# A change to a kernel

A Trainium2 kernel in raw Bass. Each change is traced through the code before it is run; then its result is given, and at the end why.

## The inputs

The reference program's inputs, by name, type and shape:

~~~text
x: float32 [4, 512, 512]
ctx_2048: float32 [4, 512, 512]
L0_ffn_attn_norm_w: float32 [512]
L0_ffn_q_w: float32 [2048, 512]
L0_ffn_k_w: float32 [512, 512]
L0_ffn_v_w: float32 [512, 512]
L0_ffn_o_w: float32 [512, 2048]
L0_ffn_q_norm_w: float32 [128]
L0_ffn_k_norm_w: float32 [128]
L0_ffn_ffn_norm_w: float32 [512]
L0_ffn_gate_w: float32 [8, 512]
L0_ffn_wg: float32 [8, 352, 512]
L0_ffn_wu: float32 [8, 352, 512]
L0_ffn_wd: float32 [8, 512, 352]
~~~

## The kernel

This version passes the check below. Parts that the changes do not touch are left out, as marked.

~~~python
import concourse.bass as bass
from concourse import mybir
from contextlib import ExitStack
F32 = mybir.dt.float32
F32R = mybir.dt.float32r
BF16 = mybir.dt.bfloat16
U32 = mybir.dt.uint32
I32 = mybir.dt.int32
ALU = mybir.AluOpType
ACT = mybir.ActivationFunctionType
AX = mybir.AxisListType
B, S, D = 4, 512, 512
P = 128
NT = B * S // P
TT = S // P
KC = D // P
HD = 128
HQ, HKV = 16, 4
G = HQ // HKV
E, I = 8, 352
IC = -(-I // P)
IP = IC * P
CH = 512
# ... lines 24 to 32 left out
    def __init__(self, engine, sem, base=0):
        self.engine, self.sem, self.base, self.n = engine, sem, base, 0
# ... lines 35 to 42 left out
def rsqrt(nc, chain, out, x, t, u):
    chain(nc.vector.tensor_scalar(u.bitcast(U32), x.bitcast(U32), 1, None, ALU.logical_shift_right))
    chain(nc.vector.tensor_scalar(out.bitcast(I32), u.bitcast(I32), -1.0, RSQRT_MAGIC, ALU.mult, ALU.add))
    for _ in range(3):
# ... lines 47 to 49 left out
def build(nc, x, ctxT, w_attn, wqkvo, qn, kn, cos, sin, w_ffn, gate, wexp, ident_d, mask_d, dispf_d, disph_d, out):
    with ExitStack() as ctx:
# ... lines 52 to 55 left out
        wcolf, extra = ctx.enter_context(nc.sbuf_tensor("wcolf", [P, KC], F32)), ctx.enter_context(nc.sbuf_tensor("extra", [P, NT, 3], F32))
        last_acc = ctx.enter_context(nc.sbuf_tensor("last_acc", [P, TT, D], F32))
        x2_saved, hid_added = ctx.enter_context(nc.semaphore("x2_saved")), ctx.enter_context(nc.semaphore("hid_added"))
        mixer(nc, x, ctxT, w_attn, wqkvo, wexp, wx_dram, qn, kn, cos, sin, w_ffn, gate, ident_d, mask_d, ident, logits, wcolf, extra, last_acc, x2_saved, hid_added,
# ... lines 60 to 76 left out
FILL = {(0, 1): (('u', 4),),
        (0, 2): (('q', 0),),
        (0, 3): (('kv', 0), ('q', 1)),
        (1, 1): (('kv', 1),),
        (1, 2): (('q', 2),),
        (1, 3): (('kv', 2),),
        (2, 1): (('q', 3),),
        (2, 2): (('kv', 3),),
# ... lines 85 to 88 left out
FRONT = ({(0, 1): (('cm', 0), ('cs', 0)),
# ... lines 90 to 127 left out
SPLIT_Q = {(2, 1): (('wq', 0), ('wq', 1), ('wq', 2)),
           (3, 1): (('wq', 3), ('wq', 4), ('wq', 5))}
SPLIT_O = {(0, 1): (('wo', 0),),
           (1, 1): (('wo', 1), ('wo', 2), ('wo', 3))}
SPLIT_E = [(0, 2), (0, 3), (1, 1), (1, 2), (1, 3), (2, 1), (2, 2), (2, 3), (3, 1), (3, 2)]
FIRST_E = 5
GU = 2 * I
ECOLS = KC * GU + IC * D
PIECES = [(k * GU + u * I, I, k) for k in range(KC) for u in range(2)] + [(KC * GU + n * IP, IP, None) for n in range(IC * D // IP)]
NPIECE = E * len(PIECES)
RING_E = 2
# ... lines 139 to 142 left out
RING_W = 3
RAW = ([("q", j, c) for j in range(3) for c in range(6)] + [("o", 0, c) for c in range(G)] + [("q", 3, c) for c in range(6)]
       + [("o", j, c) for j in range(1, HKV) for c in range(G)])
NRAW = len(RAW)
# ... lines 147 to 151 left out
def units(it, h, place):
# ... lines 153 to 169 left out
    if it >= FIRST_E and slot in SPLIT_E:
        m = (it - FIRST_E) * len(SPLIT_E) + SPLIT_E.index(slot)
        if m < NPIECE:
            yield "ew", m
def mixer(nc, x, ctxT, w_attn, wqkvo, wexp, wx_dram, qn, kn, cos, sin, w_ffn, gate_d, ident_d, mask_d, ident, logits, wcolf, extra, last_acc,
          x2_saved, hid_added, row_dram, out):
    with ExitStack() as ctx:
        def sb(name, shape, dt=F32):
            return ctx.enter_context(nc.sbuf_tensor(name, shape, dt))
        def sem(name):
            return ctx.enter_context(nc.semaphore(name))
# ... lines 181 to 189 left out
        tab = {(n, f): sb(f"tab_{n}_{f}", [P, TT, HD]) for n in "qk" for f in "cs"}
# ... lines 191 to 193 left out
        w = [sb(f"w_{n}", [P, NCH, CH], F32R) for n in ("hi", "lo")]
        raw = [sb(f"stage{i}", [P, CH], F32R) for i in range(RING_W)]
        stage = [t[:, :].bitcast(F32) for t in raw]
        ehi = [sb(f"ehi{i}", [P, IP], F32R) for i in range(RING_E)]
        hT = [sb(f"hT_{n}", [P, KC, S], F32R) for n in ("hi", "lo")]
        rot = [sb(f"rot{i}", [P, R]) for i in range(2)]
        r = sb("r", [P, TT, R])
        qT = [sb(f"qT_{n}", [P, G, S], F32R) for n in ("hi", "lo")]
        kT = [[sb(f"kT{i}_{n}", [P, S], F32R) for n in ("hi", "lo")] for i in range(2)]
        v = [sb(f"v{i}", [P, TT, HD]) for i in range(LAG + 1)]
        prob = [sb(f"prob{i}", [P, sum(KEYS)]) for i in range(LAG + 1)]
        pT = sb("pT", [P, sum(QS)])
        aT = [sb(f"aT_{n}", [P, RING_A, S], F32R) for n in ("hi", "lo")]
        ssum, rn = sb("ssum", [P, TT, G + 1]), sb("rn", [P, TT, G + 1])
        n1, n2, n15 = (sb(n, [P, TT * (G + 1)]) for n in ("n1", "n2", "n15"))
        nscale = [sb(f"nscale{i}", [P, TT, G]) for i in range(2)]
        bias, total, rtotal = sb("bias", [P, G * TT]), sb("total", [P, G * TT]), sb("rtotal", [P, G * TT])
        NB = KC * TT
        cb = sb("cb", [P, KC, S])
        camax, camaxall, cinv, cscale = (sb(n, [P, NB]) for n in ("camax", "camaxall", "cinv", "cscale"))
        xw = [sb(f"xw{i}", [P, D]) for i in range(2)]
        xm = sb("xm", [P, D])
        xT = sb("xT", [P, KC, P])
        amax_all, ainv_all, ascale_all = (sb(n, [P, TT, KC]) for n in ("amax_all", "ainv_all", "ascale_all"))
        cmx, cmb = sb("cmx", [NB, 1]), sb("cmb", [NB, P])
        first_rows = [xw[0][:, :], xw[1][:, :], prob[0][:, 0:D], prob[0][:, D:2 * D]]
        stats, mv = sb("stats", [P, TT, 6]), sb("mv", [P, TT, 2])
        stats2, mv2 = sb("stats2", [P, TT, 6]), sb("mv2", [P, TT, 2])
        var, rstd, nmr, t1, t2 = (sb(n, [P, TT]) for n in ("var", "rstd", "nmr", "t1", "t2"))
        var2, rstd2, nmr2, ms = (sb(n, [P, TT]) for n in ("var2", "rstd2", "nmr2", "msq"))
        amax, ainv, ascale = ([sb(f"{n}{i}", [P, KC]) for i in range(2)] for n in ("amax", "ainv", "ascale"))
        rms_in, rms = sb("rms_in", [P, TT]), extra[:, :, 0]
        tables_at = prob[1]
        cos_sb, sin_sb = tables_at[:, 0:TT * H], tables_at[:, TT * H:2 * TT * H]
        hrow = {"q": tables_at[:, 4 * HD:5 * HD], "k": tables_at[:, 5 * HD:6 * HD]}
        wneg = {"q": tables_at[:, 6 * HD:6 * HD + H], "k": tables_at[:, 6 * HD + H:7 * HD]}
        zero = tables_at[:, 7 * HD:7 * HD + H]
        bank = [ctx.enter_context(nc.psum_tensor(f"bank{i}", [P, S], F32)) for i in range(8)]
        AUX, SC, PT, PV = 2, 3, 5, 7
        TR = (PT, PT + 1, AUX, PT, AUX)
        FIRST_T, FIRST_P = (PT, PT + 1, AUX, PV), (0, 1, SC, SC + 1)
        const_in, table_in, table_step = sem("const_in"), sem("table_in"), sem("table_step")
        stage_in = [sem(f"stage_in{i}") for i in range(RING_W)]
        wq_in, wkv_in, wo_in = ([sem(f"{n}{i}") for i in range(2)] for n in ("wq_in", "wkv_in", "wo_in"))
        q_saved, kv_saved, o_saved = ([sem(f"{n}{i}") for i in range(2)] for n in ("q_saved", "kv_saved", "o_saved"))
        ehi_saved, elo_saved = [sem(f"ehi_saved{i}") for i in range(RING_E)], [sem(f"elo_saved{i}") for i in range(RING_W)]
        exp_hi, exp_lo = sem("exp_hi"), sem("exp_lo")
        wqkv_hi, wqkv_lo, wo_hi, wo_lo = sem("wqkv_hi"), sem("wqkv_lo"), sem("wo_hi"), sem("wo_lo")
        projq, projkv = sem("projq"), sem("projkv")
        q_squared, kv_squared = sem("q_squared"), sem("kv_squared")
        q_rotated, kv_rotated, rope_added, k_ready = sem("q_rotated"), sem("kv_rotated"), sem("rope_added"), sem("k_ready")
        qk_tr, qk_hi, qk_lo = sem("qk_tr"), sem("qk_hi"), sem("qk_lo")
        scored, biased, exp_done, inverted = sem("scored"), sem("biased"), sem("exp_done"), sem("inverted")
        prob_ready, prob3_ready, norm_seed, norm_done, pool_own = (sem(n) for n in ("prob_ready", "prob3_ready", "norm_seed", "norm_done", "pool_own"))
        pt_tr, pt_copied, pv_step = sem("pt_tr"), sem("pt_copied"), sem("pv_step")
        at_hi, at_lo, o_done, o_added = sem("at_hi"), sem("at_lo"), sem("o_done"), sem("o_added")
        dve_own = sem("dve_own")
        x_in, c_in = [sem(f"x_in{t}") for t in range(TT)], [sem(f"c_in{k}") for k in range(KC)]
        camax_done, callmax_done, cinv_ready, cv_ready, cr_ready, cd_ready = (sem(n) for n in (
            "camax_done", "callmax_done", "cinv_ready", "cv_ready", "cr_ready", "cd_ready"))
        norm1_ready, xhat_ready, ainv_ready, xv_ready, xr_ready, xd_ready = (sem(n) for n in (
            "norm1_ready", "xhat_ready", "ainv_ready", "xv_ready", "xr_ready", "xd_ready"))
        xt_done, xT_ready, xp_done, x1_ready, norm2_ready, r2_ready = (sem(n) for n in (
            "xt_done", "xT_ready", "xp_done", "x1_ready", "norm2_ready", "r2_ready"))
        acc_ready, ht_done, hhi_ready, hlo_ready, x1_saved = (sem(n) for n in (
            "acc_ready", "ht_done", "hhi_ready", "hlo_ready", "x1_saved"))
        squared, rms_ready, rt_done, tok_ready, rl_done, lg_ready, gate_ready = (sem(n) for n in (
            "squared", "rms_ready", "rt_done", "tok_ready", "rl_done", "lg_ready", "gate_ready"))
        cm_turned, cm_row, cm_spread, cm_back, first_added = (sem(n) for n in ("cm_turned", "cm_row", "cm_spread", "cm_back", "first_added"))
        first_saved = [sem(f"first_saved{i}") for i in range(2)]
        block = ctx.enter_context(nc.Block())
        def wqkv(j, i):
            return aT[i] if j == 0 else w[i]
        def wq(j, i, k):
            return wqkv(j, i)[:, k, :]
        def wkv(j, i, k):
            return wqkv(j, i)[:, KC + k // 2, (k % 2) * 2 * HD:(k % 2 + 1) * 2 * HD]
        def q_bank(j, t):
            return bank[0] if j else bank[(0, SC)[t % 2]]
        def kv_bank(j, t):
            return bank[1] if j else bank[(1, SC + 1)[t % 2]]
        def tr_bank(f, t):
            return bank[AUX] if f else bank[FIRST_T[t]]
        def wo(i, h):
# ... lines 278 to 283 left out
        def _(sp):
# ... lines 285 to 297 left out
            def load_raw(n):
                kind, j, c = RAW[n]
                if n >= RING_W:
                    old, oj, oc = RAW[n - RING_W]
# ... lines 302 to 305 left out
                sp.dma_start(stage[n % RING_W], wqkvo[j, c if kind == "q" else QKV + c, :, :]).then_inc(stage_in[n % RING_W], 16)
            def load_exp(m):
                n = NRAW + m
                if m < RING_W:
                    sp.wait_ge(wo_lo, NIT - RING_W + m + 1)
                else:
                    sp.wait_ge(elo_saved[n % RING_W], 16 * ((m - RING_W) // RING_W + 1))
                e, (at, cols, _) = m // len(PIECES), PIECES[m % len(PIECES)]
                sp.dma_start(stage[n % RING_W][:, 0:cols], wexp[e, :, at:at + cols]).then_inc(stage_in[n % RING_W], 16)
            def save_exp(m):
                e, (at, cols, _) = m // len(PIECES), PIECES[m % len(PIECES)]
                sp.wait_ge(exp_hi, m + 1)
                sp.dma_start(wx_dram[e, 0, :, at:at + cols], ehi[m % RING_E][:, 0:cols].bitcast(F32)).then_inc(ehi_saved[m % RING_E], 16)
                sp.wait_ge(exp_lo, m + 1)
                sp.dma_start(wx_dram[e, 1, :, at:at + cols], stage[(NRAW + m) % RING_W][:, 0:cols]).then_inc(elo_saved[(NRAW + m) % RING_W], 16)
            def save_split(g, lo, hi, saved):
                for i in range(2):
                    sp.dma_start(ws_dram[g, i, :, lo * CH:hi * CH], (wqkv(g, i) if hi <= QKV else w[i])[:, lo:hi, :].rearrange("p c n -> p (c n)").bitcast(F32)).then_inc(saved[i], 16)
            def load_split(g, lo, hi, saved, landed):
                for i in range(2):
                    sp.wait_ge(saved[i], 16 * HKV if lo >= QKV else 16 * (HKV - 1))
                    if g == 0 and hi <= QKV:
                        sp.wait_ge(first_saved[i], 32)
                    sp.dma_start(w[i][:, lo:hi, :].rearrange("p c n -> p (c n)").bitcast(F32), ws_dram[g, i, :, lo * CH:hi * CH]).then_inc(landed[i], 16)
# ... lines 330 to 354 left out
            for n in range(RING_W):
                load_raw(n)
            for dst, src in ((mask_sb[:, :], mask_d), (wcolf[:, :], w_ffn), (gate[:, :, :], gate_d)):
                sp.dma_start(dst, src).then_inc(table_in, 16)
            for n in range(RING_W, QKV):
# ... lines 360 to 366 left out
            for it in range(NIT):
# ... lines 368 to 386 left out
                for h in range(G):
                    for place in range(1, 4):
                        for kind, m in units(it, h, place):
                            if kind == "ew":
                                save_exp(m)
                                if m + RING_W < NPIECE:
                                    load_exp(m + RING_W)
# ... lines 394 to 397 left out
                        if (h, place) == (2, 1) and 2 <= it <= HKV:
                            save_o(it - 1)
                        if (h, place) == (2, 1) and HKV <= it + 2 < NIT:
                            load_q(it + 2)
                        if (h, place) == (2, 2) and HKV <= it + 2 < NIT:
                            load_kv(it + 2)
                if it >= HKV:
                    load_o(it)
                if it == FIRST_E - 1:
                    for m in range(RING_W):
                        load_exp(m)
            save_x2(B - 1)
            sp.wait_ge(x1_saved, 16 * TT * B)
            for i in range(RING_E):
                sp.wait_ge(ehi_saved[i], 16 * ((NPIECE - i + RING_E - 1) // RING_E))
            for i in range(RING_W):
                sp.wait_ge(elo_saved[i], 16 * ((NPIECE - (i - NRAW) % RING_W + RING_W - 1) // RING_W))
        @block.gpsimd
        def _(pool):
            def column_maxima(f):
                pool.wait_ge(camax_done, KC * (f + 1))
                nc.gpsimd.partition_all_reduce(camaxall[:, :], camax[:, :], P, bass.bass_isa.ReduceOp.max).then_inc(callmax_done, 1)
            def add_hidden(b):
                pool.wait_ge(x1_saved, 16 * TT * (b + 1))
                pool.wait_ge(o_added, TT * HKV * (b + 1))
                pool.dma_start(out[b * S:(b + 1) * S, :].rearrange("(t p) d -> p t d", p=P), acc[b % RING_X][:, :, :], accum_op=ALU.add).then_inc(hid_added, 16)
            def add_rope(j, t):
                if j == 0:
                    pool.wait_ge(kv_rotated, t + 1)
                    nc.gpsimd.tensor_tensor(r[:, t, G * HD:R], r[:, t, G * HD:R], rot[t % 2][:, G * HD:R], ALU.add).then_inc(rope_added, 1)
                    return
                pool.wait_ge(kv_rotated, TT * j + t + 1)
                nc.gpsimd.tensor_tensor(r[:, t, :], r[:, t, :], rot[t % 2][:, :], ALU.add).then_inc(rope_added, 1)
# ... lines 431 to 436 stand in the diff
                pool.wait_ge(norm_seed, j + 1)
                for i in range(3):
                    own.chain(nc.gpsimd.tensor_tensor(n1[:, :], y, y, ALU.mult))
                    own.chain(nc.gpsimd.tensor_tensor(n2[:, :], n1[:, :], half, ALU.mult))
                    own.chain(nc.gpsimd.tensor_tensor(n1[:, :], n15[:, :], n2[:, :], ALU.subtract))
                    if i < 2:
                        own.chain(nc.gpsimd.tensor_tensor(y, y, n1[:, :], ALU.mult))
                nc.gpsimd.tensor_tensor(y, y, n1[:, :], ALU.mult).then_inc(norm_done, 1)
                assert own.n == NEWTON_STEPS
            def normalise(it, h, q):
                pool.wait_ge(inverted, 16 * it + 4 * h + q + 1)
                p = prob[(G * it + h) % (LAG + 1)][:, P_AT[q]:P_AT[q] + KEYS[q]]
                nc.gpsimd.tensor_tensor(p, p, rtotal[:, 4 * h + q:4 * h + q + 1].broadcast_to([P, KEYS[q]]), ALU.mult).then_inc(prob_ready, 1)
            def tables():
                pool.wait_ge(table_in, 16 * 3)
                pool.wait_ge(const_in, 16 * 6)
                pool.wait_ge(cr_ready, KC)
                nc.gpsimd.tensor_copy(mask[:, :], mask_sb[:, :])
                nc.gpsimd.memset(zero, 0.0).then_inc(table_step, 1)
                pool.wait_ge(table_step, 1)
                for n in "qk":
                    nc.gpsimd.tensor_tensor(wneg[n], zero, hrow[n][:, H:HD], ALU.subtract).then_inc(table_step, 1)
                pool.wait_ge(table_step, 3)
                c3, s3 = cos_sb.rearrange("p (t h) -> p t h", h=H), sin_sb.rearrange("p (t h) -> p t h", h=H)
                for n in "qk":
                    for a in range(2):
                        sl = slice(a * H, (a + 1) * H)
                        other = hrow[n][:, 0:H] if a else wneg[n]
                        nc.gpsimd.tensor_tensor(tab[n, "c"][:, :, sl], c3, hrow[n][:, sl].unsqueeze(1).broadcast_to([P, TT, H]), ALU.mult).then_inc(table_step, 1)
                        nc.gpsimd.tensor_tensor(tab[n, "s"][:, :, sl], s3, other.unsqueeze(1).broadcast_to([P, TT, H]), ALU.mult).then_inc(table_step, 1)
            nc.gpsimd.memset(n15[:, :], 1.5).then_inc(pool_own, 1)
            tables()
            for t in range(TT):
                add_first(t)
            for t in range(TT):
# ... lines 472 to 478 stand in the diff
                    normalise(it, h, 0)
                    normalise(it, h, 1)
                    for kind, i in units(it, h, 1):
                        if kind in work:
                            work[kind](i)
                    normalise(it, h, 2)
                    for place in (2, 3):
                        for kind, i in units(it, h, place):
                            if kind in work:
                                work[kind](i)
        @block.tensor
        def _(pe):
            def transposes_x(f, t, after=None):
                n = TT * f + t
                pe.wait_ge(xd_ready, n + 1)
                if f and t in (0, 3):
                    pe.wait_ge(qk_lo, (G + 1) * (HKV * (f - 1) + (2 if t == 0 else 3)))
                if f and t:
                    pe.wait_ge(x1_ready, n)
                for k in range(KC):
                    last = nc.tensor.transpose(tr_bank(f, t)[:, k * P:(k + 1) * P], (xw[t % 2] if f else first_rows[t])[:, k * P:(k + 1) * P], ident[:, :])
                last.then_inc(xt_done, 1)
            def product_x(f, t):
                n = TT * f + t
                pe.wait_ge(xT_ready, n + 1)
                pe.wait_ge(cd_ready, KC * (f + 1))
                for k in range(KC):
                    last = nc.tensor.matmul(bank[AUX][:, :], xT[:, k, :], cb[:, k, :], start=(k == 0), stop=(k == KC - 1))
                last.then_inc(xp_done, 1)
            def first_maxima():
                pe.wait_ge(camax_done, KC)
                nc.tensor.transpose(bank[PV][0:NB, 0:P], camax[:, :], ident[:, :]).then_inc(cm_turned, 1)
                pe.wait_ge(cm_spread, 1)
# ... lines 512 to 560 left out
            def project(j, t, kv):
# ... lines 562 to 564 left out
                elif t == 0 and not kv:
                    pe.wait_ge(hlo_ready, TT * (b + 1))
                if t == 0 and j < HKV:
                    pe.wait_ge(wqkv_lo, QKV * j + (QKV if kv else KC))
                elif t == 0:
                    for i in range(2):
                        pe.wait_ge(wkv_in[i] if kv else wq_in[i], 16 * (j - HKV + 1))
                need(pe, kv_rotated if kv else q_rotated, TT * j + t if j else t - 1)
                if t == 0:
                    need(pe, o_added, TT * (j - 2))
                if j == 0 and not kv:
                    pe.wait_ge(x1_ready, TT)
                o = kv_bank(j, t)[:, 0:2 * HD] if kv else q_bank(j, t)[:, :]
                for k in range(KC):
                    for n, (a, c) in enumerate(SPLITS):
                        last = nc.tensor.matmul(o, hT[a][:, k, t * P:(t + 1) * P], wkv(j, c, k) if kv else wq(j, c, k),
                                                start=(k == 0 and n == 0), stop=(k == KC - 1 and n == 2))
                last.then_inc(projkv if kv else projq, 1)
# ... lines 583 to 629 left out
            def output(o, t):
# ... lines 631 to 641 left out
                for h in range(G):
                    for n, (a, c) in enumerate(SPLITS):
                        last = nc.tensor.matmul(bank[t % 2][:, :], aT[a][:, (G * o + h) % RING_A, t * P:(t + 1) * P], wo(c, h),
# ... lines 645 to 659 left out
            for it in range(NIT):
                b, g = divmod(it, HKV)
                work = {"q": lambda t: project(it + 1, t, False), "kv": lambda t: project(it + 1, t, True), "o": lambda t: output(it - 1, t),
# ... lines 663 to 665 left out
                def fill(h, place):
                    for kind, i in units(it, h, place):
                        if kind in work:
                            work[kind](i)
# ... lines 670 to 710 left out
        def _(act):
# ... lines 712 to 746 left out
            def dequantise_ctx(f, k):
                act.wait_ge(cr_ready, KC * f + k + 1)
                for n in range(TT):
                    sl = slice(n * P, (n + 1) * P)
                    last = nc.scalar.activation(cb[:, k, sl], cb[:, k, sl], ACT.Copy, scale=cscale[:, k * TT + n:k * TT + n + 1])
                last.then_inc(cd_ready, 1)
            def hidden(f, t):
                act.wait_ge(norm2_ready, f + 1)
                act.wait_ge(x1_saved, 16 * TT * (f + 1))
                nc.scalar.activation(acc[f % RING_X][:, t, :], acc[f % RING_X][:, t, :], ACT.Identity, scale=rstd2[:, t:t + 1],
                                     bias=nmr2[:, t:t + 1]).then_inc(acc_ready, 1)
            def hi_h(f, t):
                act.wait_ge(ht_done, TT * f + t + 1)
                nc.scalar.activation(hT[0][:, :, t * P:(t + 1) * P], tr_bank(f, t)[:, :].rearrange("p (k n) -> p k n", n=P), ACT.Copy).then_inc(hhi_ready, 1)
            def hi_qkv(j, c):
                n = RAW.index(("q", j, c))
                act.wait_ge(stage_in[n % RING_W], 16 * (n // RING_W + 1))
                if j >= 2:
                    act.wait_ge(projq if c < KC else projkv, TT * j)
                    act.wait_ge(q_saved[0] if c < KC else kv_saved[0], 16 * (j - 1))
                for sl, scale_w in pieces(c):
                    last = nc.scalar.activation(wqkv(j, 0)[:, c, sl], stage[n % RING_W][:, sl], ACT.Copy, scale=scale_w)
                last.then_inc(wqkv_hi, 1)
            def hi_o(j, c):
                n = RAW.index(("o", j, c))
                act.wait_ge(stage_in[n % RING_W], 16 * (n // RING_W + 1))
                need(act, o_done, TT * j)
                need(act, o_saved[0], 16 * j)
                nc.scalar.activation(w[0][:, QKV + c, :], stage[n % RING_W], ACT.Copy).then_inc(wo_hi, 1)
            def hi_exp(m):
                n, (_, cols, k) = NRAW + m, PIECES[m % len(PIECES)]
                act.wait_ge(stage_in[n % RING_W], 16 * (n // RING_W + 1))
                if m == 0:
                    act.wait_ge(table_in, 16 * 3)
                if m >= RING_E:
                    act.wait_ge(ehi_saved[m % RING_E], 16 * (m // RING_E))
                o, i = ehi[m % RING_E][:, 0:cols], stage[n % RING_W][:, 0:cols]
                if k is None:
                    nc.scalar.activation(o, i, ACT.Copy).then_inc(exp_hi, 1)
                else:
                    nc.scalar.activation(o, i, ACT.Copy, scale=wcolf[:, k:k + 1]).then_inc(exp_hi, 1)
            def square_rows(rb, t):
                act.wait_ge(o_added, TT * (HKV * (rb + 1) - 1) + t + 1)
                act.wait_ge(xt_done, TT * min(rb + 3, B))
                if rb:
                    act.wait_ge(rms_ready, rb)
                need(act, squared, TT * rb + t - 1)
                nc.scalar.activation(xw[t % 2][:, :], acc[rb % RING_X][:, t, :], ACT.Square, accum_out=rms_in[:, t:t + 1]).then_inc(squared, 1)
            def last_copy(t):
                act.wait_ge(rt_done, NT - TT + t + 1)
                act.wait_ge(qk_tr, (G + 1) * NIT)
                nc.scalar.activation(r[:, t, 0:D], bank[AUX + t][:, :], ACT.Copy).then_inc(tok_ready, 1)
            def copy_tok(rb, t):
                n = TT * rb + t
                act.wait_ge(rt_done, n + 1)
                need(act, rl_done, n)
                nc.scalar.activation(xT[:, :, :], bank[AUX][:, :].rearrange("p (k n) -> p k n", n=P), ACT.Copy).then_inc(tok_ready, 1)
            def square_q(j, t):
                act.wait_ge(projq, TT * j + t + 1)
                if j:
                    act.wait_ge(rope_added, TT * j + t - 1)
                else:
                    need(act, first_added, t - 1)
                for h in range(G):
                    last = nc.scalar.activation(rot[t % 2][:, h * HD:(h + 1) * HD], q_bank(j, t)[:, h * HD:(h + 1) * HD], ACT.Square,
                                                accum_out=ssum[:, t, h:h + 1])
                last.then_inc(q_squared, 1)
            def square_kv(j, t):
                b = j // HKV
                act.wait_ge(projkv, TT * j + t + 1)
                if t == 0:
                    act.wait_ge(r2_ready, b + 1)
# ... lines 819 to 842 left out
            for dst, src in ((ident[:, :], ident_d), (wcol[:, :], w_attn), (cos_sb, cos), (sin_sb, sin),
                             (hrow["q"], qn.rearrange("(a d) -> a d", a=1).broadcast_to([P, HD])),
                             (hrow["k"], kn.rearrange("(a d) -> a d", a=1).broadcast_to([P, HD]))):
# ... lines 846 to 881 left out
            for it in range(NIT):
                b, g = divmod(it, HKV)
                work = {"q": lambda t: square_q(it + 1, t), "kv": lambda t: square_kv(it + 1, t),
# ... lines 885 to 889 left out
                        "wq": lambda c: hi_qkv(it + 2, c), "wo": lambda c: hi_o(it - 1, c), "ew": hi_exp}
                def fill(h, place):
                    for kind, i in units(it, h, place):
                        if kind in work:
                            work[kind](i)
# ... lines 895 to 924 left out
        def _(dve):
# ... lines 926 to 958 left out
            def first_spread():
# ... lines 960 to 962 left out
                nc.vector.tensor_copy(cmb[:, :], cmx[:, :].broadcast_to([NB, P])).then_inc(cm_spread, 1)
            def round_fp8(z):
# ... lines 965 to 967 left out
                return nc.vector.scalar_tensor_tensor(z, xm[:, :], FP8_ROUND, z, ALU.mult, ALU.subtract)
# ... lines 969 to 1004 left out
                own.wait()
                for t in range(TT):
                    own.done(nc.vector.bn_aggr(mv2[:, t, :], stats2[:, t, :]))
                own.wait()
                own.chain(nc.vector.tensor_scalar(var2[:, :], mv2[:, :, 1], 1e-5, None, ALU.add))
                need(dve, acc_ready, TT * f)
                rsqrt(nc, own.chain, rstd2[:, :], var2[:, :], t1[:, :], t2[:, :])
                nc.vector.scalar_tensor_tensor(nmr2[:, :], mv2[:, :, 0], -1.0, rstd2[:, :], ALU.mult, ALU.mult).then_inc(norm2_ready, 1)
                own.chain(nc.vector.tensor_tensor(t1[:, :], rstd2[:, :], rstd2[:, :], ALU.mult))
                own.chain(nc.vector.tensor_tensor(ms[:, :], t1[:, :], mv2[:, :, 1], ALU.mult))
                own.chain(nc.vector.tensor_scalar(ms[:, :], ms[:, :], 1e-6, None, ALU.add))
            def hidden_norm(f):
                rows = slice(f * TT, (f + 1) * TT)
                own.done(nc.vector.tensor_scalar(hms[:, rows], ms[:, :], 0.5e-6, None, ALU.mult))
                rsqrt(nc, own.chain, r2[:, rows], ms[:, :], t1[:, :], t2[:, :])
                dve.sem_inc(r2_ready, 1)
            def lo_h(f, t):
                dve.wait_ge(hhi_ready, TT * f + t + 1)
                sl = slice(t * P, (t + 1) * P)
                nc.vector.tensor_tensor(hT[1][:, :, sl], tr_bank(f, t)[:, :].rearrange("p (k n) -> p k n", n=P), hT[0][:, :, sl].bitcast(F32),
                                        ALU.subtract).then_inc(hlo_ready, 1)
            def lo_qkv(j, c):
                n = RAW.index(("q", j, c))
                dve.wait_ge(wqkv_hi, QKV * j + c + 1)
                if j >= 2:
                    dve.wait_ge(q_saved[1] if c < KC else kv_saved[1], 16 * (j - 1))
                for sl, scale_w in pieces(c):
                    last = nc.vector.scalar_tensor_tensor(wqkv(j, 1)[:, c, sl], stage[n % RING_W][:, sl], scale_w, wqkv(j, 0)[:, c, sl].bitcast(F32),
                                                          ALU.mult, ALU.subtract)
                last.then_inc(wqkv_lo, 1)
            def lo_o(j, c):
                n = RAW.index(("o", j, c))
                dve.wait_ge(wo_hi, G * j + c + 1)
# ... lines 1038 to 1051 stand in the diff
                own.chain(nc.vector.tensor_scalar(rms_in[:, :], rms_in[:, :], 1.0 / D, 1e-6, ALU.mult, ALU.add))
                rsqrt(nc, own.chain, rms[:, rows], rms_in[:, :], t1[:, :], t2[:, :])
                dve.sem_inc(rms_ready, 1)
            def keep_logits(rb, t):
                n = TT * rb + t
                dve.wait_ge(rl_done, n + 1)
                nc.vector.tensor_scalar(logits[:, n, :], bank[AUX][:, 0:E], extra[:, n, 0:1], None, ALU.mult).then_inc(lg_ready, 1)
            def rotate(j, t, kv):
                n, at, heads, name = (kv_bank(j, t)[:, 0:HD], G * HD, 1, "k") if kv else (q_bank(j, t)[:, :], 0, G, "q")
                src = n.rearrange("p (h d) -> p h d", h=heads)
                if kv:
                    dve.wait_ge(kv_squared, TT * j + t + 1)
                    if j == 0:
                        need(dve, rope_added, t - 1)
                else:
                    dve.wait_ge(q_squared, TT * j + t + 1)
                    if j:
                        dve.wait_ge(rope_added, TT * j + t - 1)
                    else:
                        need(dve, first_added, t - 1)
                    if t == 0 and j:
                        dve.wait_ge(qk_tr, (G + 1) * j)
                o = r[:, t, at:at + heads * HD].rearrange("p (h d) -> p h d", h=heads)
                o2 = rot[t % 2][:, at:at + heads * HD].rearrange("p (h d) -> p h d", h=heads)
                c, s = tab[name, "c"][:, t, :], tab[name, "s"][:, t, :]
                nc.vector.tensor_tensor(o, src, c.unsqueeze(1).broadcast_to([P, heads, HD]), ALU.mult)
                nc.vector.tensor_tensor(o2[:, :, 0:H], src[:, :, H:HD], s[:, 0:H].unsqueeze(1).broadcast_to([P, heads, H]), ALU.mult)
                last = nc.vector.tensor_tensor(o2[:, :, H:HD], src[:, :, 0:H], s[:, H:HD].unsqueeze(1).broadcast_to([P, heads, H]), ALU.mult)
                last.then_inc(kv_rotated if kv else q_rotated, 1)
            def rest_kv(j, t):
                rotate(j, t, True)
            def start_norms(j):
                b = j // HKV
                flat, u = ssum[:, :, :].rearrange("p t h -> p (t h)"), n1[:, :]
                own.chain(nc.vector.scalar_tensor_tensor(ssum[:, :, :], ssum[:, :, :], 0.5 / HD,
                                                         hms[:, b * TT:(b + 1) * TT].unsqueeze(2).broadcast_to([P, TT, G + 1]), ALU.mult, ALU.add))
# ... lines 1088 to 1098 left out
            def apply_norms(j):
# ... lines 1100 to 1102 left out
                nc.vector.tensor_tensor(k, k, rn[:, :, G:G + 1].broadcast_to([P, TT, HD]), ALU.mult).then_inc(k_ready, 1)
# ... lines 1104 to 1117 left out
            def lo_attn(s):
# ... lines 1119 to 1121 left out
                nc.vector.tensor_tensor(aT[1][:, s % RING_A, :], bank[PV][:, :], aT[0][:, s % RING_A, :].bitcast(F32), ALU.subtract).then_inc(at_lo, 1)
            def lo_qk(j, i):
                dve.wait_ge(qk_hi, (G + 1) * j + i + 1)
                hi, lo = (kT[j % 2][0][:, :], kT[j % 2][1][:, :]) if i == 0 else (qT[0][:, i - 1, :], qT[1][:, i - 1, :])
                nc.vector.tensor_tensor(lo, bank[TR[i]][:, :], hi.bitcast(F32), ALU.subtract).then_inc(qk_lo, 1)
# ... lines 1127 to 1147 left out
            for c in range(RING_W):
                lo_qkv(0, c)
            for t in range(TT):
                add_product(0, t)
            sum_norm(0)
            lo_qkv(0, 3)
            for t in range(TT):
                lo_h(0, t)
            hidden_norm(0)
            lo_qkv(0, 4)
            lo_qkv(0, 5)
            dve.wait_ge(table_in, 16 * 3)
            nc.vector.tensor_tensor(gate[:, :, :], gate[:, :, :], wcolf[:, :].unsqueeze(2).broadcast_to([P, KC, E]), ALU.mult).then_inc(gate_ready, 1)
            dve.wait_ge(table_step, 11)
            for t in range(TT):
                rotate(0, t, False)
                lo_qkv(1, t)
            for t in range(TT):
                rest_kv(0, t)
            start_norms(0)
            first_norms()
            apply_norms(0)
            for i in range(G):
                lo_qk(0, i)
            lo_qkv(1, 4)
            lo_qkv(1, 5)
            for it in range(NIT):
                b, g = divmod(it, HKV)
                work = {"q": lambda t: rotate(it + 1, t, False), "kv": lambda t: rest_kv(it + 1, t), "o": lambda t: add_output(it - 1, t),
                        "t": lambda i: lo_qk(it + 1, i), "u": lambda i: lo_qk(it, i),
                        "n": lambda _: start_norms(it + 1), "m": lambda _: apply_norms(it + 1),
                        "xb": lambda t: rows_stats(b + 1, t), "xn": lambda _: rows_norm(b + 1), "xa": lambda t: row_scales(b + 1, t),
                        "xr": lambda t: round_rows(b + 1, t), "cm": lambda _: ctx_maxima(b + 1), "cs": lambda _: ctx_scales(b + 1),
# ... lines 1181 to 1187 stand in the diff
                            work[kind](i)
                for h in range(G):
                    s = G * it + h - LAG
                    maxima(it, h, 0)
                    maxima(it, h, 1)
                    invert(it, h, 0)
                    invert(it, h, 1)
                    maxima(it, h, 2)
                    fill(h, 1)
                    invert(it, h, 2)
                    maxima(it, h, 3)
                    fill(h, 2)
                    invert(it, h, 3)
                    if s >= 0:
                        lo_attn(s)
                    fill(h, 3)
            for s in range(G * NIT - LAG, G * NIT):
                lo_attn(s)
            for t in range(TT):
                add_output(NIT - 1, t)
            route_norm(B - 1)
            dve.wait_ge(rl_done, NT)
            nc.vector.tensor_tensor(logits[:, NT - TT:NT, :], bank[PV][:, 0:TT * E].rearrange("p (t e) -> p t e", e=E),
                                    rms[:, NT - TT:NT].unsqueeze(2).broadcast_to([P, TT, E]), ALU.mult).then_inc(lg_ready, TT)
            dve.wait_ge(lg_ready, NT)
NTILE = B * S * 2 // P + E - 1
NTP = 40
RING_WE = 4
ROUND23 = 1.5 * 2.0 ** 23
NG = 4
EARLY = 2
def dispatch(nc, dispf_d, disph_d, load_expert, logits, idg, ids, first, second, eoff, eneed, ecum, extra, xg, x_in, x2_saved, row_dram, out):
    with ExitStack() as ctx:
        def sb(name, shape, dt=F32):
            return ctx.enter_context(nc.sbuf_tensor(name, shape, dt))
        def sem(name):
            return ctx.enter_context(nc.semaphore(name))
        JT = 2 * NT
# ... lines 1226 to 1234 left out
        sl, hi = sb("sl", [P, JT]), sb("hi", [P, JT])
# ... lines 1236 to 1257 left out
        def _(sp):
# ... lines 1259 to 1266 left out
        def _(pool):
# ... lines 1268 to 1277 left out
        def _(act):
# ... lines 1279 to 1281 left out
            nc.scalar.activation(iotas[:, :, :], iotab.unsqueeze(2).broadcast_to([P, P, JT]), ACT.Copy).then_inc(spread, 1)
# ... lines 1283 to 1285 left out
        def _(pe):
# ... lines 1287 to 1297 left out
        def _(dve):
# ... lines 1299 to 1301 left out
            def wide(t):
                return t[:, :].unsqueeze(2).broadcast_to(row)
# ... lines 1304 to 1310 left out
            V.tensor_tensor(prob[:, :, :], logits[:, :, :], wide(top), ALU.subtract).then_inc(shifted, 1)
# ... lines 1312 to 1321 left out
            V.tensor_tensor(excl[:, :], incl[:, :], chT[:, :], ALU.subtract).then_inc(counted, 1)
# ... lines 1323 to 1331 left out
            own.chain(V.tensor_scalar(nt[:, :], nt[:, :], ROUND23, None, ALU.subtract))
            own.chain(V.tensor_tensor_scan(cum[:, :], one8[:, :], nt[:, :], 0.0, ALU.mult, ALU.add))
            own.chain(V.tensor_tensor(base[:, :], cum[:, :], nt[:, :], ALU.subtract))
            own.chain(V.tensor_scalar(base[:, :], base[:, :], float(P), None, ALU.mult))
            own.chain(V.tensor_tensor(slot[:, :].rearrange("p (e t) -> p e t", t=NT), pos[:, :].rearrange("p (e t) -> p e t", t=NT),
                                      base[:, :].unsqueeze(2).broadcast_to([P, E, NT]), ALU.add))
# ... lines 1338 to 1342 left out
            own.chain(V.tensor_scalar(hi[:, :], sl[:, :], 63.5, 1.0 / P, ALU.subtract, ALU.mult))
            own.chain(V.tensor_scalar(hi[:, :], hi[:, :], ROUND23, None, ALU.add))
            own.chain(V.tensor_scalar(hi[:, :], hi[:, :], ROUND23, None, ALU.subtract))
            own.done(V.tensor_copy(hib[:, :], hi[:, :]))
            own.chain(V.scalar_tensor_tensor(lob[:, :], hi[:, :], -float(P), sl[:, :], ALU.mult, ALU.add))
            grid = [P, NTP, JT]
            dve.wait_ge(h_in, 16)
            own.chain(V.tensor_tensor(same[:, :, :], i40b.rearrange("p (i n) -> p i n", n=JT), hib[:, :].unsqueeze(1).broadcast_to(grid), ALU.is_equal))
            own.done(V.tensor_tensor(rhs[:, 0, :, :], same[:, :, :], code.unsqueeze(1).broadcast_to(grid), ALU.mult))
            own.chain(V.tensor_scalar(rhs[:, 1, :, :], same[:, :, :], pidx, None, ALU.mult))
            dve.wait_ge(spread, 1)
            for c in range(2):
                some = slice(c * NT, (c + 1) * NT)
                V.tensor_tensor(oh[:, :, some], iotas[:, :, some], lob[:, some].unsqueeze(1).broadcast_to([P, P, NT]), ALU.is_equal).then_inc(onehots, 1)
            own.chain(V.tensor_tensor(ge[:, :, :], tile_no.unsqueeze(2).broadcast_to([P, NTP, E]),
                                      cum[:, :].unsqueeze(1).broadcast_to([P, NTP, E]), ALU.is_ge))
# ... lines 1359 to 1378 left out
def experts(nc, load_expert, we, gu_in, dn_in, ident, idg, ids, first, second, eoff, eneed, ecum, xg, x_in, last_acc, hid_added, row_dram, out):
    with ExitStack() as ctx:
        def sb(name, shape, dt=F32):
            return ctx.enter_context(nc.sbuf_tensor(name, shape, dt))
        def sem(name):
            return ctx.enter_context(nc.semaphore(name))
        half, ws = [sb(f"half{i}", [P, 1]) for i in range(2)], [sb(f"ws{i}", [P, 1]) for i in range(2)]
        xT = [[sb(f"xT{i}_{n}", [P, KC, P], F32R) for i in range(2)] for n in ("hi", "lo")]
        sg = [sb(f"sg{i}", [P, I]) for i in range(2)]
        h = [sb(f"hh{i}", [P, IP]) for i in range(2)]
        hT = [[sb(f"hT2_{i}_{n}", [P, IC, P], F32R) for i in range(2)] for n in ("hi", "lo")]
        y = [sb(f"y{i}", [P, D]) for i in range(3)]
        xtr = ctx.enter_context(nc.psum_tensor("xtr", [P, D], F32))
        gu = [[ctx.enter_context(nc.psum_tensor(f"gu{i}_{u}", [P, D], F32)) for u in range(2)] for i in range(2)]
# ... lines 1393 to 1401 left out
        def _(sp):
# ... lines 1403 to 1424 left out
        def _(pool):
# ... lines 1426 to 1442 left out
        def _(pe):
# ... lines 1444 to 1496 left out
        def _(act):
# ... lines 1498 to 1527 left out
        def _(dve):
            def lo_x(i):
# ... lines 1530 to 1532 left out
                nc.vector.tensor_tensor(xT[1][i % 2][:, :, :], xtr[:, :].rearrange("p (k n) -> p k n", n=P), xT[0][i % 2][:, :, :].bitcast(F32),
                                        ALU.subtract).then_inc(xT_ready, 1)
# ... lines 1535 to 1546 left out
            for i in range(NTILE):
# ... lines 1548 to 1557 left out
                nc.vector.tensor_tensor(hT[1][i % 2][:, :, :], htr[:, 0:IP].rearrange("p (c n) -> p c n", n=P), hT[0][i % 2][:, :, :].bitcast(F32),
                                        ALU.subtract).then_inc(hT_ready, 1)
                slot_weight(i)
def kernel(x, ctx_2048, L0_ffn_attn_norm_w, L0_ffn_q_w, L0_ffn_k_w, L0_ffn_v_w, L0_ffn_o_w, L0_ffn_q_norm_w, L0_ffn_k_norm_w,
# ... lines 1562 to 1572 left out
    kv = np.concatenate([kT, vT], axis=2).reshape(HKV, 2, 2, P, 2 * HD)
    wqkvo[:, 4:6] = kv.transpose(0, 1, 3, 2, 4).reshape(HKV, 2, P, 512)
# ... lines 1575 to 1609 left out
~~~

## The check

Each version is built for the chip and then run in the instruction-level simulator with its race detector on. The run must end, and the outputs must be finite and agree with the reference within bounds. A version can fail by a data race, a semaphore race, a deadlock, NaN or inf, wrong values, a read of memory that it has not written, or a refusal by the build. The simulator fills memory that was never written with NaN and refuses most reads of bytes that still belong to an earlier tile. The race detector takes semaphore waits and drains, with what follows from them, as order. Queue order serves between TensorE's matmuls and transposes, except in the row-tile case below; on another engine it does not order a compute instruction's write after an earlier compute instruction's read, whatever the distance. It also counts as data races, when nothing orders them, two engines on one PSUM bank and 32-partition quadrant, reads included; two matmuls from different row tiles of one tiling mode into one bank and quadrant; and two Pool instructions in which different Q7 cores both read or both write the same 16 partitions, the cores being counted from each operand's start partition. A wait on an engine's compute instruction covers its earlier compute instructions. Most reads of SBUF or PSUM bytes last written under another tensor's name are refused, padding included.

## Change 1, to the kernel above

~~~diff
--- before.py
+++ after.py
@@ -431,6 +431,14 @@
             def add_first(t):
                 pool.wait_ge(q_rotated, t + 1)
                 nc.gpsimd.tensor_tensor(r[:, t, 0:G * HD], r[:, t, 0:G * HD], rot[t % 2][:, 0:G * HD], ALU.add).then_inc(first_added, 1)
+            def lo_exp(m):
+                n, (_, cols, k) = NRAW + m, PIECES[m % len(PIECES)]
+                pool.wait_ge(exp_hi, m + 1)
+                o, i, hi = raw[n % RING_W][:, 0:cols], stage[n % RING_W][:, 0:cols], ehi[m % RING_E][:, 0:cols].bitcast(F32)
+                if k is None:
+                    nc.gpsimd.tensor_tensor(o, i, hi, ALU.subtract).then_inc(exp_lo, 1)
+                else:
+                    nc.gpsimd.scalar_tensor_tensor(o, i, wcolf[:, k:k + 1], hi, ALU.mult, ALU.subtract).then_inc(exp_lo, 1)
             def newton(j):
                 own = Steps(pool, pool_own, 1 + NEWTON_STEPS * (j - 1))
                 y, half = rn[:, :, :].rearrange("p t h -> p (t h)"), ssum[:, :, :].rearrange("p t h -> p (t h)")
@@ -472,7 +480,7 @@
                 add_rope(0, t)
             for it in range(NIT):
                 b, g = divmod(it, HKV)
-                work = {"kv": lambda t: add_rope(it + 1, t), "n": lambda _: newton(it + 1), "cm": lambda _: column_maxima(b + 1)}
+                work = {"kv": lambda t: add_rope(it + 1, t), "n": lambda _: newton(it + 1), "cm": lambda _: column_maxima(b + 1), "ew": lo_exp}
                 if g == 1 and b:
                     add_hidden(b - 1)
                 for h in range(G):
@@ -1038,14 +1046,6 @@
                 need(dve, o_saved[1], 16 * j)
                 nc.vector.tensor_tensor(w[1][:, QKV + c, :], stage[n % RING_W], w[0][:, QKV + c, :].bitcast(F32),
                                         ALU.subtract).then_inc(wo_lo, 1)
-            def lo_exp(m):
-                n, (_, cols, k) = NRAW + m, PIECES[m % len(PIECES)]
-                dve.wait_ge(exp_hi, m + 1)
-                o, i, hi = raw[n % RING_W][:, 0:cols], stage[n % RING_W][:, 0:cols], ehi[m % RING_E][:, 0:cols].bitcast(F32)
-                if k is None:
-                    nc.vector.tensor_tensor(o, i, hi, ALU.subtract).then_inc(exp_lo, 1)
-                else:
-                    nc.vector.scalar_tensor_tensor(o, i, wcolf[:, k:k + 1], hi, ALU.mult, ALU.subtract).then_inc(exp_lo, 1)
             def route_norm(rb):
                 dve.wait_ge(squared, TT * (rb + 1))
                 rows = slice(rb * TT, (rb + 1) * TT)
@@ -1181,7 +1181,7 @@
                         "cr": lambda k: round_ctx(b + 1, k), "xp": lambda t: add_product(b + 1, t), "yn": lambda _: sum_norm(b + 1),
                         "yr": lambda _: hidden_norm(b + 1), "ht": lambda t: lo_h(b + 1, t),
                         "rn": lambda _: route_norm(b - 1), "rl": lambda t: keep_logits(b - 1, t),
-                        "wq": lambda c: lo_qkv(it + 2, c), "wo": lambda c: lo_o(it - 1, c), "ew": lo_exp}
+                        "wq": lambda c: lo_qkv(it + 2, c), "wo": lambda c: lo_o(it - 1, c)}
                 def fill(h, place):
                     for kind, i in units(it, h, place):
                         if kind in work:
~~~

### Trace

1. The diff, hunk by hunk.
   - Hunk 1 adds `lo_exp(m)` to Pool. It waits `exp_hi`, reads `stage`, `ehi` and `wcolf`, writes `raw[n % 3]`, and increments `exp_lo`.
   - Hunk 2 adds `"ew": lo_exp` to Pool's work table.
   - Hunk 3 removes `lo_exp` from the Vector engine, with its wait `exp_hi >= m + 1`.
   - Hunk 4 drops `"ew"` from the Vector engine's table.

2. Counts. `PIECES` has 4·2 + 3·512/384 = 12 entries, so NPIECE = 96. Ten slots per iteration from it = 5 place the last piece, m = 95, at it = 14, slot (2,1). Pool calls `units` for places 1, 2 and 3, so it meets every slot in ascending m. `exp_lo` still rises once per piece, to 96.

3. Are the operands legal on Pool? `raw`, `stage`, `ehi` and `wcolf` are all SBUF tensors, so Pool's ban on PSUM is not touched. All operands start at partition 0, so each Q7 core keeps its own 16 partitions. The Trainium skill does not say whether Pool takes `scalar_tensor_tensor`; nothing printed shows a refusal.

4. Are the inputs present? `stage` is filled by `load_exp`; ACT waits `stage_in` before its read, and Pool waits for ACT's `exp_hi`. `wcolf` arrives under `table_in`, and Pool's `tables()` ran `pool.wait_ge(table_in, 16 * 3)` at the start. The in-place write to `raw` comes after ACT's read through the same `exp_hi`. These reads are ordered.

5. Is the stage slot reused safely? `save_exp(m)` waits `exp_lo >= m + 1` before it sends the low half. `load_exp(m + 3)` then waits `elo_saved`. This handoff names Pool's instruction directly, so the move does not weaken it.

6. Is `ehi` reused safely? It has two slots. `hi_exp(m)` rewrites `ehi[m % 2]` after `act.wait_ge(ehi_saved[m % RING_E], 16 * (m // RING_E))`. For m = 2 that is `ehi_saved[0] >= 16`, the high save of piece 0. In `save_exp(0)` that DMA is issued after `exp_hi >= 1` and before `sp.wait_ge(exp_lo, 1)`. It therefore proves that the DMA has read `ehi[0]`, not that `lo_exp(0)` has.

7. Does the stage wait cover it? For m = 2 the stage was preloaded, with no `exp_lo` involved. For m = 4 at (1,3), `load_exp(4)` follows `save_exp(1)`, which needs `exp_lo >= 2`. That covers `lo_exp(0)` and `lo_exp(1)`, while the reader of `ehi[0]` in question is `lo_exp(2)`. For a middle piece m, the chain reaches m-3, one short of the m-2 needed.

8. What gave the order before? `lo_exp` stood in the Vector engine's `fill(h, 1)` ahead of `maxima(it, h, 3)`, and at other places ahead of later `maxima` and `invert` calls. The attention chain can carry these to ACT; ACT's own attention lines are left out. On Pool that cover is lost, since later Vector instructions no longer follow `lo_exp`.

9. Does some Pool signal after `lo_exp(m-2)` reach ACT in time? For m = 2 at (1,1), `lo_exp(0)` is at (0,2), after `normalise(5, 0, 2)`. So even a full use of head 0's `prob_ready` does not cover it. Besides `exp_lo`, Pool's next signals are `add_rope(6, 0)` at (0,3) and head 1's `normalise`. The former is awaited by `square_q(6, 2)` through `rope_added >= 4j + 1`, at (1,2), after (1,1). The latter serves head 1's own probabilities, used `LAG` heads later.

10. A later trip, m = 4 at (1,3): `lo_exp(2)` is at (1,1), and `units` yields `"ew"` last, so `add_rope(6, 1)` precedes it. `square_q(6, 3)`, which awaits that rope, is at (2,1) in any case. `add_rope(6, 2)` is at (1,3) itself and is awaited later still. For m = 3 at (1,2), `square_q(6, 2)` reaches only `add_rope(6, 0)`, which precedes `lo_exp(1)` in slot (0,3). Some uncovered pair remains on each trip tried.

11. Could it hang? Pool's `lo_exp` needs ACT's `hi_exp`, which needs earlier loads and saves; those need, among others, earlier `hi_exp` and `lo_exp`. No cycle shows in printed lines, though ACT's full order is left out.

12. Ranking. The write of `ehi[m % 2]` by ACT against Pool's read in `lo_exp(m-2)` has no visible order, and a detector that takes only waits as order would report it whichever engine is faster. Hidden ACT waits on Pool are the remaining doubt, as is the unverified Pool opcode. The forecast is a data race on `ehi`.

Verdict before the run: it fails with a data race (chance of passing: 14 in 100).

### Result

The version was refused by the build.

~~~text
ValueError: I-1347: Engine Pool is invalid for TensorScalarPtr instruction. Must be DVE. A scalar_tensor_tensor runs only on the Vector engine (DVE), and the compiler refuses the program. Use nc.vector.scalar_tensor_tensor
  line 59, in build: mixer(nc, x, ctxT, w_attn, wqkvo, wexp, wx_dram, qn, kn, cos, sin, w_ffn, gate, ident_d, mask_d, ident, logits, wcolf, extra, last_acc, x2_saved, hid_added,
  line 415, in mixer: @block.gpsimd
  line 496, in _: work[kind](i)
  line 441, in lo_exp: nc.gpsimd.scalar_tensor_tensor(o, i, wcolf[:, k:k + 1], hi, ALU.mult, ALU.subtract).then_inc(exp_lo, 1)
~~~

## Trying a fix

The build refuses `scalar_tensor_tensor` on Pool: that form runs only on the Vector engine. The added `nc.gpsimd.scalar_tensor_tensor` in Pool's `lo_exp` is reached at `m = 0`, because piece 0 has `k = 0`. The plain `tensor_tensor` branch is the form Pool already uses. A repair that keeps `lo_exp` on Pool can supply the product and the difference as two Pool instructions, with a completion wait or an explicit drain between them, since different instructions touch the same slot. `pool_own` is counted by `newton`, so a separate semaphore keeps its bases. Piece `m` with a scale is number `2 * KC * (m // 12) + m % 12 + 1`. The move also leaves `ehi` open: `hi_exp(m)` waits only for the high save, which does not cover Pool's read in `lo_exp(m - 2)`. ACT needs `exp_lo >= m - 1`.

~~~diff
--- before.py
+++ after.py
@@ -238,5 +238,5 @@
         q_saved, kv_saved, o_saved = ([sem(f"{n}{i}") for i in range(2)] for n in ("q_saved", "kv_saved", "o_saved"))
         ehi_saved, elo_saved = [sem(f"ehi_saved{i}") for i in range(RING_E)], [sem(f"elo_saved{i}") for i in range(RING_W)]
-        exp_hi, exp_lo = sem("exp_hi"), sem("exp_lo")
+        exp_hi, exp_lo, exp_scaled = sem("exp_hi"), sem("exp_lo"), sem("exp_scaled")
         wqkv_hi, wqkv_lo, wo_hi, wo_lo = sem("wqkv_hi"), sem("wqkv_lo"), sem("wo_hi"), sem("wo_lo")
         projq, projkv = sem("projq"), sem("projkv")
@@ -439,5 +439,7 @@
                     nc.gpsimd.tensor_tensor(o, i, hi, ALU.subtract).then_inc(exp_lo, 1)
                 else:
-                    nc.gpsimd.scalar_tensor_tensor(o, i, wcolf[:, k:k + 1], hi, ALU.mult, ALU.subtract).then_inc(exp_lo, 1)
+                    nc.gpsimd.tensor_tensor(i, i, wcolf[:, k:k + 1].broadcast_to([P, cols]), ALU.mult).then_inc(exp_scaled, 1)
+                    pool.wait_ge(exp_scaled, 2 * KC * (m // len(PIECES)) + m % len(PIECES) + 1)
+                    nc.gpsimd.tensor_tensor(o, i, hi, ALU.subtract).then_inc(exp_lo, 1)
             def newton(j):
                 own = Steps(pool, pool_own, 1 + NEWTON_STEPS * (j - 1))
@@ -789,4 +791,5 @@
                 if m >= RING_E:
                     act.wait_ge(ehi_saved[m % RING_E], 16 * (m // RING_E))
+                    act.wait_ge(exp_lo, m - RING_E + 1)
                 o, i = ehi[m % RING_E][:, 0:cols], stage[n % RING_W][:, 0:cols]
                 if k is None:
~~~

Both Pool instructions use `tensor_tensor`, with the broadcast that `normalise` already uses, so the refusal should go. The count reaches 8 per expert, 64 in all, and each subtraction waits for its own product. The ACT wait orders the rewrite of `ehi` after its reader, two slots earlier. The risks are a cycle through left-out ACT lines, an order that the Vector engine's removed `exp_hi` wait gave to something else, and one more semaphore. The loads already depend on `lo_exp(m - 3)`, which makes a cycle less likely. Chance of passing: 77 in 100.

The patched version passed the check.

The run confirms that the two-step form builds and passes; the patched version was not run on a chip. The patch cures the refusal and keeps `lo_exp` on Pool. No run tested the added ACT wait alone; it holds `hi_exp(m)` until `lo_exp(m - 2)`, a reader of the `ehi` slot that it rewrites, has ended. "each subtraction waits for its own product" holds for 64 pieces; the other 32 have none.

## Why change 1 failed

The rule comes from the build's message: `scalar_tensor_tensor` runs only on the Vector engine, and the build refuses it on Pool. Before the change the operation stood in the Vector engine's `lo_exp` as `nc.vector.scalar_tensor_tensor`, which kept it legal. `tensor_tensor` carries no such limit: Pool already used it with a broadcast operand in `normalise`.

On a chip. The build refuses this version, so no program exists and nothing reaches a chip.

The trace in hindsight. Step 3 went wrong. It took "nothing printed shows a refusal" as enough and let the operand check close without a rule for the opcode. Step 12 called the opcode a doubt, yet ranked a race above a refusal that would come before any run. Every printed `scalar_tensor_tensor` outside the change is on `nc.vector`, or on `V` in the `dve` function of `dispatch`, while Pool's printed compute calls are `tensor_tensor`, `tensor_copy`, `memset` and `partition_all_reduce`. That contrast was a warning, though not the rule itself.

The counts in steps 2 and 7 recount correctly. The `ehi` race of steps 6 to 10 was not tested by any run. It is likely real, since `ehi_saved` proves only that the DMA has read the slot, but left-out ACT lines could hold a wait that orders it. The patched version closes it either way with `act.wait_ge(exp_lo, m - RING_E + 1)` before ACT rewrites `ehi[m % RING_E]`.

To carry over. When a block moves from the Vector engine to Pool, check each opcode for Pool before tracing any order; `scalar_tensor_tensor` is Vector only, and an opcode that no printed Pool line uses should not be passed for lack of a stated rule.
